# A change to a kernel

A Trainium2 kernel in raw Bass. Each change is traced through the code before it is run; then its result is given, and at the end why.

## The inputs

From the reference program:

~~~python
kernel_name = 'mk_xattn_ffn_d2_seqx_r4_6f47c1'
~~~

The reference program's inputs, by name, type and shape:

~~~text
x: float32 [16, 256, 512]
ctx_2048: float32 [16, 256, 512]
L0_xattn_Wi: float32 [1536, 16]
L0_xattn_bi: float32 [16]
L0_xattn_Wf: float32 [1536, 16]
L0_xattn_bf: float32 [16]
L0_xattn_ln_scale: float32 [512]
L0_ffn_gate_weight: float32 [32, 512]
L0_ffn_gate_up_proj: float32 [32, 384, 512]
L0_ffn_down_proj: float32 [32, 512, 192]
L0_ffn_merge_groups: int32 [32]
L0_ffn_dominant_experts: int32 [8]
L1_xattn_ssm_kernel: float32 [32, 512]
L1_xattn_D: float32 [32]
L1_ffn_gate_w: float32 [512, 7]
L1_ffn_expert_bias: float32 [7]
L1_ffn_shared_w1: float32 [1, 512, 512]
L1_ffn_shared_w2: float32 [1, 256, 512]
L1_ffn_routed_w1: float32 [7, 512, 512]
L1_ffn_routed_w2: float32 [7, 256, 512]
~~~

## The kernel

This version passes the check below. Parts that the changes do not touch are left out, as marked.

~~~python
import itertools
from contextlib import ExitStack
import concourse.bass as bass
from concourse import mybir
F32 = mybir.dt.float32
BF16 = mybir.dt.bfloat16
I32 = mybir.dt.int32
U32 = mybir.dt.uint32
F32R = mybir.dt.float32r
ALU = mybir.AluOpType
ACT = mybir.ActivationFunctionType
AX = mybir.AxisListType.X
P = 128
BANK = 512
class Queue:
    def __init__(self, engine, step):
        self.run, self.step, self.steps, self.passed = engine, step, 0, {}
    def wait_ge(self, sem, value):
        if value > self.passed.get(id(sem), 0):
            self.run.wait_ge(sem, value)
            self.passed[id(sem)] = value
    def settle(self, ins):
        ins.then_inc(self.step, 1)
        self.steps += 1
        self.wait_ge(self.step, self.steps)
class Banks:
    def __init__(self, filled, emptied):
        self.filled, self.emptied = filled, emptied
        self.count, self.place = [0] * len(filled), {}
    def plan(self, key, bank):
        self.place[key] = (bank, self.count[bank])
        self.count[bank] += 1
    def at(self, *key):
        bank, n = self.place[key]
        return bank, self.filled[bank], self.emptied[bank], n
# ... lines 36 to 48 left out
def build_program(nc, io, shapes):
    B, S, D = shapes["x"]
    T = B * S
    KT = D // P
    NH = shapes["bi"][0]
    DH = D // NH
    NE, NG = shapes["gate_weight"][0], shapes["dominant"][0]
    FI = shapes["down_t"][1]
    CH, L = shapes["ssm"]
    HR = S // CH
    ER = shapes["gate_w"][1]
    FF = shapes["shared_w2"][0]
    CAP = max(1, int(1.0 * T / ER))
    TOKT = T // P
    ST = S // P
    BLK = 4
    NB = BLK * P
    EPS_LN, EPS_X = 1e-5, 1e-6
# ... lines 67 to 69 left out
    JH = GH * FI // P
    NV = NH * VW
    QUADS = NH // 4
    ROW = D + 8
    SPAD = -(-CAP // 8) * 8
    main = ExitStack()
    with main:
        named = {}
        def signal(name):
            if name not in named:
                named[name] = main.enter_context(nc.semaphore(name))
            return named[name]
# ... lines 82 to 85 left out
        sp = Queue(nc.sync, signal("sp_step"))
        psum = main.enter_context(nc.psum_tensor("psum", [P, 8 * BANK], F32))
        bank_t = [psum[:, i * BANK:(i + 1) * BANK] for i in range(8)]
        banks = Banks([signal(f"bank{i}_filled") for i in range(8)], [signal(f"bank{i}_emptied") for i in range(8)])
        x2_d = nc.dram_tensor("x2_scratch", [T, D], F32)
        q3_d = nc.dram_tensor("xn3_t_scratch", [D, T], F32)
        xn2_d = nc.dram_tensor("xn2_scratch", [T, D], F32)
        x3_d = nc.dram_tensor("x3_scratch", [T, D], F32)
        slots_d = nc.dram_tensor("slots_scratch", [ER * SPAD, D + 8], F32)
        kpad_d = nc.dram_tensor("ssm_padded_scratch", [CH, P - 1 + L + 1], F32)
        def sbuf(ctx, name, shape, dt=F32):
            return ctx.enter_context(nc.sbuf_tensor(name, shape, dt))
        ident = sbuf(main, "ident", [P, P])
        ident_b = sbuf(main, "ident_b", [P, P], BF16)
        minus_half = sbuf(main, "minus_half", [P, 2 * NH])
        bn = sbuf(main, "bn", [P, BLK, 6])
        mv = sbuf(main, "mv", [P, BLK, 2])
        rstd = sbuf(main, "rstd", [P, BLK])
# ... lines 104 to 108 left out
        pool.run.affine_select(out=ident[:, :], in_=ident[:, :], compare_op=ALU.not_equal,
                               fill=1.0, base=0, pattern=[[-1, P]], channel_multiplier=1).then_inc(ident_made, 1)
# ... lines 111 to 126 left out
        def product(out, lhs, rhs, first, last):
            pe.run.matmul(out, lhs[0], rhs[0], start=first, stop=False)
            pe.run.matmul(out, lhs[0], rhs[1], start=False, stop=False)
            return pe.run.matmul(out, lhs[1], rhs[0], start=False, stop=last)
        both = ExitStack()
        with both:
# ... lines 133 to 135 left out
            w_gate = [sb(f"w_gate_{c}", [P, KT, GH * FI], F32R) for c in "hl"]
            w_up = [sb(f"w_up_{c}", [P, KT, GH * FI], F32R) for c in "hl"]
            w_down = [sb(f"w_down_{c}", [P, JH, D], F32R) for c in "hl"]
            of_group = sb("of_group", [3 * NE, NG, FI], BF16)
            sel = sb("sel", [3 * NE, T], BF16)
            xn_t1 = [sb(f"xn_t_{c}", [P, KT, S], F32R) for c in "hl"]
            xn2 = sb("xn2", [P, ST, D])
            th = [sb(f"th{i}", [P, S]) for i in range(2)]
            a_t = [sb(f"a_t_{c}", [P, JH, S], F32R) for c in "hl"]
# ... lines 145 to 156 left out
            def weight_pieces(half, stages):
                for gl in range(GH):
                    v = stages[gl % len(stages)].rearrange("p (k n) -> p k n", k=KT)
                    cols = slice(gl * FI, (gl + 1) * FI)
# ... lines 161 to 197 left out
            def gate_up_pe(b, half, jl, xt):
                cols = slice(jl * P, (jl + 1) * P)
# ... lines 200 to 252 left out
            with one:
# ... lines 254 to 306 left out
                x_moved = [signal(f"x{i}_loaded_then_stored") for i in range(3)]
# ... lines 308 to 423 left out
                def tensor_attention():
                    pe.wait_ge(patterns_made, 4)
                    pe.wait_ge(group_ready, 1)
                    for name, b, *at in order:
# ... lines 428 to 482 left out
                        elif name == "weighted":
# ... lines 484 to 489 left out
                            terms = [(0, 0), (0, 1), (1, 0), (1, 1), (0, 2), (2, 0)]
# ... lines 491 to 884 left out
                def sync_attention():
# ... lines 886 to 913 left out
                    for name, b, *at in order:
# ... lines 915 to 922 left out
                        elif name == "store_x2":
# ... lines 924 to 926 left out
                            sp.run.dma_start(x2v[b], x_t[b % 3][:, :, :]).then_inc(x_moved[b % 3], 16)
                    sp.wait_ge(xn2_stored, 16 * B)
                    for i in range(3):
                        sp.wait_ge(x_moved[i], 32 * len(range(i, B, 3)))
# ... lines 931 to 935 left out
            nc.all_engine_barrier()
            two = ExitStack()
            with two:
# ... lines 939 to 1006 left out
                def scalar_second():
                    for piece, parts_of in weight_pieces(1, stages):
                        act.wait_ge(stage2_loaded[piece % 4], loaded_by(piece, 4))
                        for src, parts in parts_of:
                            act.run.copy(parts[0], src).then_inc(weight_high, 1)
                    for name, b, *at in order2:
                        if name == "turn":
                            for i in range(ST):
                                bank, filled, emptied, n = banks.at(name, b, i)
                                act.wait_ge(filled, n + 1)
                                if b >= 2:
                                    _, gate_filled, _, gate_n = banks.at("gate_up", b - 2, 1, JH - 1)
# ... lines 1019 to 1032 left out
                def vector_second():
                    for piece, parts_of in weight_pieces(1, stages):
                        dve.wait_ge(stage2_loaded[piece % 4], loaded_by(piece, 4))
                        for m, (src, parts) in enumerate(parts_of):
                            dve.wait_ge(weight_high, SPLITS + splits_before(piece) + m + 1)
                            dve.run.tensor_tensor(parts[1], src, parts[0].bitcast(F32), ALU.subtract).then_inc(weight_low, 1)
                    for name, b, *at in order2:
                        if name == "turn":
                            for i in range(ST):
# ... lines 1042 to 1044 left out
                                dve.run.tensor_tensor(xn_t2[b % 2][1][:, :, i * P:(i + 1) * P],
                                                      bank_t[bank].rearrange("p (k n) -> p k n", k=KT),
                                                      xn_t2[b % 2][0][:, :, i * P:(i + 1) * P].bitcast(F32),
                                                      ALU.subtract).then_inc(emptied, 1)
# ... lines 1049 to 1072 left out
                def sync_second():
                    for piece, _ in weight_pieces(1, stages):
# ... lines 1075 to 1077 left out
                    def fetch(b):
                        if b >= B:
                            return
                        if b >= 2:
                            for i in range(ST):
                                bank, filled, emptied, n = banks.at("turn", b - 2, i)
# ... lines 1084 to 1101 left out
                                bank, filled, emptied, n = banks.at(name, b, i)
                                sp.wait_ge(emptied, n + 1)
                            sp.run.dma_start(q3_d[:, b * S:(b + 1) * S].rearrange("(k p) n -> p k n", p=P),
                                             xn3_t[b % 2][:, :, :]).then_inc(q3_stored[b % 2], 16)
                    for i in range(3):
                        sp.wait_ge(xp_moved[i], 32 * len(range(i, B, 3)))
                    for i in range(2):
                        sp.wait_ge(q3_stored[i], 16 * len(range(i, B, 2)))
                tensor_second()
                scalar_second()
                vector_second()
                gpsimd_second()
# ... lines 1114 to 1400 stand in the diff
                return sbuf(ctx, name, shape, dt)
            FT = FF // P
            HALF = SPAD // 2
            N7 = ER * TOKT
            NBLK = T // NB
            NT = -(-SPAD // P)
            BIG = 1 << 20
            PIECES = KT + FT
            w1_raw = sbd("w1_raw", [P, KT, 2 * FF])
            w2_raw = sbd("w2_raw", [P, FT, D])
            w1s = [[sbd(f"w1_{i}_{c}", [P, KT, 2 * FF], F32R) for c in "hl"] for i in range(2)]
            w2s = [[sbd(f"w2_{i}_{c}", [P, FT, D], F32R) for c in "hl"] for i in range(2)]
            sg = [sbd(f"sg{i}", [P, NB]) for i in range(2)]
            pr = sbd("pr", [P, NB])
            at1 = [sbd(f"at_{c}", [P, FT, NB], F32R) for c in "hl"]
            gw = [sbd(f"gw_{c}", [P, KT, ER], F32R) for c in "hl"]
            w_order = [(io["shared_w1"], io["shared_w2"])] + [(io["routed_w1"][e], io["routed_w2"][e]) for e in range(ER)]
# ... lines 1418 to 1431 left out
            def expert_piece_act(n, i):
# ... lines 1433 to 1438 left out
                act.run.copy(parts[0], src).then_inc(expert_high, 1)
            def expert_piece_dve(n, i):
# ... lines 1441 to 1443 left out
                dve.run.tensor_tensor(parts[1], src, parts[0].bitcast(F32), ALU.subtract).then_inc(expert_low, 1)
            def plan_hidden(call, f, half_):
                banks.plan(("hidden", call, f, half_), 2 * f + half_)
            def hidden_pe(call, n, f, half_, c0, w, xt):
# ... lines 1448 to 1450 left out
                cols = slice(half_ * FF + f * P, half_ * FF + (f + 1) * P)
# ... lines 1452 to 1459 left out
            def hidden_split_act(call, f, c0, w, at_, out_key):
# ... lines 1461 to 1465 left out
                act.run.copy(at_[0][:, f, c0:c0 + w], pr[:, 0:w]).then_inc(hidden_high, 1)
            def hidden_dve(call, f, c0, w, at_):
# ... lines 1468 to 1472 left out
                dve.run.tensor_tensor(pr[:, 0:w], sg[f][:, 0:w], bank_t[bank][:, 0:w], ALU.mult).then_inc(emptied, 1)
                dve.wait_ge(emptied, m + 1)
                dve.wait_ge(hidden_high, call * FT + f + 1)
                dve.run.tensor_tensor(at_[1][:, f, c0:c0 + w], pr[:, 0:w], at_[0][:, f, c0:c0 + w].bitcast(F32),
                                      ALU.subtract).then_inc(hidden_low, 1)
            tok = ExitStack()
            with tok:
# ... lines 1480 to 1500 left out
                base = sbd("base", [P, ER], ctx=tok)
# ... lines 1502 to 1531 left out
                def shared_sections():
                    section = [("tile", 1, j) for j in range(BLK)]
                    for blk in range(NBLK):
                        n = blk * BLK + BLK
                        for s in range(2 * FT + 1):
# ... lines 1537 to 1540 left out
                            turned = s < BLK and n + s < TOKT
# ... lines 1542 to 1627 left out
                def tile_split_act(run, i):
# ... lines 1629 to 1631 left out
                    if run == 0 and blk >= 2:
                        _, f_, _, m = banks.at("logits", blk - 2)
                        act.wait_ge(f_, m + 1)
                    elif run == 1 and blk < 2:
                        _, f_, _, m = banks.at("logits", NBLK - 2 + blk)
                        act.wait_ge(f_, m + 1)
                    elif run == 1:
                        _, f_, _, m = banks.at("hidden", blk - 2, FT - 1, 0)
# ... lines 1640 to 1673 left out
                def vector_shared():
# ... lines 1675 to 1693 left out
                    def count(limit, op, into):
# ... lines 1695 to 1707 left out
                    for name, *at in order3:
# ... lines 1709 to 1778 left out
                        elif name == "out_add":
# ... lines 1780 to 1784 left out
                            dve.run.tensor_tensor(x3i[i % 3][:, :], x3i[i % 3][:, :], bank_t[bank], ALU.add).then_inc(emptied, 1)
# ... lines 1786 to 1804 left out
                def sync_shared():
                    sp.run.dma_start(gw_raw[:, :, :], io["gate_w"].rearrange("(k p) n -> p k n", p=P)).then_inc(gate_loaded, 16)
                    sp.run.dma_start(eb[:, :], io["expert_bias"].rearrange("(a n) -> a n", a=1).broadcast_to([P, ER])
                                     ).then_inc(gate_loaded, 16)
                    for name, *at in order3:
                        if name == "weights" and at[1] == 0:
                            load_expert(at[0])
                        elif name == "out":
# ... lines 1813 to 1815 left out
                            sp.run.dma_start(x3i[i % 3][:, :], x3_d[i * P:(i + 1) * P, :]).then_inc(x3_moved[i % 3], 16)
                        elif name == "out_add":
# ... lines 1818 to 1820 left out
                            sp.run.dma_start(io["out"][i * P:(i + 1) * P, :], x3i[i % 3][:, :]).then_inc(x3_moved[i % 3], 16)
                    for i in range(3):
                        sp.wait_ge(x3_moved[i], 32 * len(range(i, TOKT, 3)))
                    sp.wait_ge(scattered, 16 * 2 * TOKT)
# ... lines 1825 to 1839 left out
            nc.all_engine_barrier()
            ex_ = ExitStack()
            with ex_:
# ... lines 1843 to 1891 left out
                def scalar_experts():
                    for name, e, i in order4:
                        if name == "turn":
# ... lines 1895 to 1897 left out
                            if e >= 2:
                                _, f_, _, m_ = banks.at("hidden", NBLK + 2 * (e - 2) + 1, FT - 1, 0)
                                act.wait_ge(f_, m_ + 1)
                            act.run.copy(xte[e % 2][0][:, :, i * P:i * P + n], turned_view(bank, n)).then_inc(slots_high, 1)
# ... lines 1902 to 1908 left out
                def vector_experts():
                    for name, e, i in order4:
                        if name == "turn":
# ... lines 1912 to 1915 left out
                            dve.run.tensor_tensor(xte[e % 2][1][:, :, i * P:i * P + n], turned_view(bank, n),
                                                  xte[e % 2][0][:, :, i * P:i * P + n].bitcast(F32), ALU.subtract).then_inc(emptied, 1)
# ... lines 1918 to 1922 left out
                        elif name == "routed":
# ... lines 1924 to 1928 left out
                            dve.run.tensor_scalar(yg[i % 3][0:n, :], bank_t[bank][0:n, :], xg[q][0:n, D + 1 + e:D + 2 + e], None,
                                                  ALU.mult).then_inc(emptied, 1)
                def gpsimd_experts():
                    for name, e, i in order4:
                        if name == "routed":
# ... lines 1934 to 1939 left out
                            pool.run.indirect_dma_start(
                                out=io["out"][:, :],
                                out_offset=bass.IndirectOffsetOnAxis(ap=xg[q][0:n, D:D + 1].bitcast(U32), axis=0),
                                in_=yg[i % 3][0:n, :], in_offset=None, bounds_check=T + P - 1, oob_is_err=True,
                                compute_op=ALU.add).then_inc(out_added[i % 3], 16)
# ... lines 1945 to 1962 left out
                scalar_experts()
                vector_experts()
                gpsimd_experts()
                sync_experts()
        nc.all_engine_barrier()
def kernel(**inputs):
    import numpy as np
    import concourse.bacc as bacc
    from concourse.bass_utils import run_bass_kernel_spmd
    a = {k: np.asarray(v) for k, v in inputs.items()}
    B, S, D = a["x"].shape
    T = B * S
# ... lines 1975 to 1984 stand in the diff
        "gate_weight_t": np.ascontiguousarray(a["L0_ffn_gate_weight"].T),
        "gate_up_t": np.ascontiguousarray(a["L0_ffn_gate_up_proj"].transpose(0, 2, 1)),
        "down_t": np.ascontiguousarray(a["L0_ffn_down_proj"].transpose(0, 2, 1)),
        "merge": a["L0_ffn_merge_groups"], "dominant": a["L0_ffn_dominant_experts"],
        "ssm": a["L1_xattn_ssm_kernel"], "skip": a["L1_xattn_D"],
        "gate_w": a["L1_ffn_gate_w"], "expert_bias": a["L1_ffn_expert_bias"],
        "shared_w1": a["L1_ffn_shared_w1"][0], "shared_w2": a["L1_ffn_shared_w2"][0],
        "routed_w1": a["L1_ffn_routed_w1"], "routed_w2": a["L1_ffn_routed_w2"],
    }
    arrays = {k: np.ascontiguousarray(v) for k, v in arrays.items()}
    nc = bacc.Bacc("TRN2", target_bir_lowering=False, num_devices=1)
    io = {k: nc.dram_tensor("in_" + k, list(v.shape), mybir.dt.from_np(v.dtype), kind="ExternalInput").ap()
          for k, v in arrays.items()}
    io["out"] = nc.dram_tensor("out_x", [T + 128, D], F32, kind="ExternalOutput").ap()
    shapes = {k: v.shape for k, v in arrays.items()}
    shapes["x"] = (B, S, D)
    shapes["gate_weight"] = a["L0_ffn_gate_weight"].shape
    build_program(nc, io, shapes)
    r = run_bass_kernel_spmd(nc, [{"in_" + k: v for k, v in arrays.items()}], core_ids=[0])
    return r.results[0]["out_x"][:T].reshape(B, S, D)
~~~

## The check

Each version is built for the chip and then run in the instruction-level simulator with its race detector on. The run must end, and the outputs must be finite and agree with the reference within bounds. A version can fail by a data race, a semaphore race, a deadlock, NaN or inf, wrong values, a read of memory that it has not written, or a refusal by the build. The simulator fills memory that was never written with NaN and refuses most reads of bytes that still belong to an earlier tile. The race detector takes semaphore waits and drains, with what follows from them, as order. Queue order serves between TensorE's matmuls and transposes, except in the row-tile case below; on another engine it does not order a compute instruction's write after an earlier compute instruction's read, whatever the distance. It also counts as data races, when nothing orders them, two engines on one PSUM bank and 32-partition quadrant, reads included; two matmuls from different row tiles of one tiling mode into one bank and quadrant; and two Pool instructions in which different Q7 cores both read or both write the same 16 partitions, the cores being counted from each operand's start partition. A wait on an engine's compute instruction covers its earlier compute instructions. Most reads of SBUF or PSUM bytes last written under another tensor's name are refused, padding included.

## Change 1, to the kernel above

~~~diff
--- before.py
+++ after.py
@@ -1114,287 +1114,306 @@
                 sync_second()
             nc.all_engine_barrier()
         late = main.enter_context(ExitStack())
-        store = sbuf(late, "store", [P, max(KT * T, TOKT * ROW)])
-        rows = store[:, 0:TOKT * ROW].rearrange("p (t c) -> p t c", c=ROW)
+        rows = sbuf(late, "rows", [P, TOKT, ROW])
         HB = B // 2
+        KB = KT * HB
         NP_ = HR * (HR // 2) + HR // 2
-        EARLY = 4
-        units = ([(h, 0) for h in range(EARLY)] + [(h, i) for h in range(EARLY, CH) for i in range(2)]
-                 + [(h, 1) for h in range(EARLY)])
-        uses = [h for n, (h, i) in enumerate(units) if n == 0 or units[n - 1][0] != h]
-        use_of = list(itertools.accumulate(int(n > 0 and units[n - 1][0] != h) for n, (h, i) in enumerate(units)))
-        N = len(units)
-        last_unit = {use_of[n]: n for n in range(N)}
+        UG = CH // 2
+        N = 2 * CH
+        NG_ = N // 2
+        TILES = TOKT // BLK
         cc = ExitStack()
         with cc:
             def sbc(name, shape, dt=F32):
                 return sbuf(cc, name, shape, dt)
-            cr = store[:, 0:KT * T].rearrange("p (k n) -> p k n", k=KT)
-            qo = sbc("qo", [P, KT, T])
-            toep_raw = [sbc(f"toep_raw{i}", [P, L]) for i in range(2)]
-            toep = [[sbc(f"toep{i}_{c}", [P, L], F32R) for c in "hl"] for i in range(2)]
-            kxs = [sbc(f"kx{i}", [P, KT * HB, 12]) for i in range(2)]
-            kv_raw = [sbc(f"kv_raw{i}", [P, KT * HB, NP_]) for i in range(2)]
-            kv = [[sbc(f"kv{i}_{c}", [P, KT * HB, NP_], F32R) for c in "hl"] for i in range(2)]
-            qx = sbc("qx", [P, KT, HB, 16])
-            yf = [sbc(f"yf{i}", [P, KT, HB, HR, HR]) for i in range(2)]
+            q_half = [sbc(f"q_half{i}", [P, KT, HB * S]) for i in range(2)]
+            toep = [sbc(f"toep{i}", [P, L]) for i in range(3)]
+            kx = [sbc(f"kx{i}", [P, 2 * KB, 12]) for i in range(2)]
+            kv = [sbc(f"kv{i}", [P, 2 * KB, NP_]) for i in range(2)]
+            qx = [sbc(f"qx{i}", [P, 2, KB, 16]) for i in range(2)]
+            yx = [sbc(f"yx{i}", [P, KB, 11 * 4]) for i in range(2)]
+            terms = [sbc(f"terms{i}", [P, KB, HR, HR]) for i in range(2)]
             fill = sbc("fill", [P, ROW])
             less_mean = sbc("less_mean", [P, BLK])
-            xl3 = [sbc(f"xl3_{i}", [P, 2, D]) for i in range(3)]
-            xl3 += [y[:, :, :, :, :].rearrange("p k b d j -> p (k b d j)")[:, i * 2 * D:(i + 1) * 2 * D].rearrange(
-                "p (t c) -> p t c", t=2) for y in yf for i in range(KT * HB * HR * HR // (2 * D))]
-            NX = len(xl3)
-            G = TOKT // 2
-            ct = io["ctx_rev"].rearrange("(k p) n -> p k n", p=P)
+            x_own = sbc("x_own", [P, BLK, D])
+            x_late = [a[:, :, :].rearrange("p n c -> p (n c)")[:, 0:BLK * D].rearrange("p (t c) -> p t c", t=BLK)
+                      for a in kv]
+            x_late += [a[:, :, :, :].rearrange("p n j c -> p (n j c)").rearrange("p (t c) -> p t c", t=BLK) for a in terms]
+            HT = TILES // 2
+            xl_of = [x_own[:, :, :]] * HT + x_late
             qd = q3_d[:, :].rearrange("(k p) n -> p k n", p=P)
-            x2p = x2_d[:, :].rearrange("(g t p) d -> g p t d", p=P, t=2)
-            x3p = x3_d[:, :].rearrange("(g t p) d -> g p t d", p=P, t=2)
+            x2p = x2_d[:, :].rearrange("(g t p) d -> g p t d", p=P, t=BLK)
+            x3p = x3_d[:, :].rearrange("(g t p) d -> g p t d", p=P, t=BLK)
             fill_zeroed = signal("fill_zeroed")
             fill_made = signal("fill_made")
             fill_stored = signal("fill_stored")
-            context_loaded = [signal(f"context_loaded{i}") for i in range(2)]
+            kx_loaded = [signal(f"kx_loaded{i}") for i in range(2)]
             query_loaded = [signal(f"query_loaded{i}") for i in range(2)]
-            toep_loaded = [signal(f"toep_loaded{i}") for i in range(2)]
-            toep_high = signal("toep_high")
-            toep_low = signal("toep_low")
-            extended = signal("rows_extended")
+            toep_loaded = [signal(f"toep_loaded{i}") for i in range(3)]
+            squared = signal("pairs_squared")
             multiplied = signal("pairs_multiplied")
-            pairs_high = signal("pairs_high")
-            pairs_low = signal("pairs_low")
             convolved = signal("convolved")
-            unfolded = signal("unfolded")
+            copied = signal("convolved_copied")
+            near_done = signal("near_terms_done")
+            crossed = signal("crossed_terms_done")
             windowed = signal("query_windowed")
-            summed = signal("pairs_summed")
-            rows_moved = [signal(f"rows{i}_loaded_then_stored") for i in range(NX)]
+            summed = signal("terms_summed")
+            turned = signal("tokens_turned")
+            tiles_added = signal("tokens_added")
+            own_moved = signal("x_own_loaded_then_stored")
+            late_moved = [signal(f"x_late{i}_loaded_then_stored") for i in range(HT)]
             row_norm_variance = signal("row_norm_variance")
+            row_norm_scale = signal("row_norm_scale")
             row_norm_inverse = signal("row_norm_inverse")
             row_normalised = signal("row_normalised")
             numbered = signal("rows_numbered")
-            for g in range(G):
-                for j in range(2):
-                    banks.plan(("residual", g, j), (2 * g + j) % 4)
-            splits_at = [n for n in range(N) if (n == 0 or use_of[n] != use_of[n - 1]) and use_of[n] + 1 < len(uses)]
+            turns = []
+            for n in range(N):
+                turns.append(("unit", n))
+                if n >= CH and (n - CH) % (CH // HT) == 2:
+                    turns.append(("tiles", (n - CH) // (CH // HT)))
+            turns += [("tiles", HT + r) for r in range(HT)]
+            set_of = {turn: i % 2 for i, turn in enumerate(turns)}
+            before_of = {turn: (turns[i - 2] if i >= 2 else None) for i, turn in enumerate(turns)}
+            def x_moved(r):
+                return (own_moved, 32 * r) if r < HT else (late_moved[r - HT], 0)
+            def set_4d(turn):
+                s = set_of[turn]
+                return psum[:, s * KT * BANK:(s + 1) * KT * BANK].rearrange("p (n c) -> p n c", c=64)
+            def window(tile, offset, steps):
+                return bass.AP(tile.tensor, tile.offset + offset, [list(tile.ap[0])] + steps)
             def tensor_convolution():
-                for n in range(N):
-                    u = use_of[n]
-                    w = toep[u % 2]
-                    pe.wait_ge(toep_low, u + 1)
-                    pe.wait_ge(pairs_low, n + 1)
-                    pe.wait_ge(unfolded, n - 1)
-                    for o in range(KT):
-                        t = bank_t[(n % 2) * KT + o]
-                        for k in range(o + 1):
-                            ins = product(t[:, 0:HB * NP_], [p[:, (o - k) * P:(o - k + 1) * P] for p in w],
-                                          [p[:, k * HB:(k + 1) * HB, :].rearrange("p b c -> p (b c)") for p in kv[n % 2]],
-                                          k == 0, k == o)
-                    ins.then_inc(convolved, 1)
-                pe.wait_ge(summed, N)
-                pe.wait_ge(unfolded, N)
-                for g in range(G):
-                    for j in range(2):
-                        bank, filled, emptied, m = banks.at("residual", g, j)
-                        pe.wait_ge(emptied, m)
-                        c = (2 * g + j) * P
-                        for k in range(KT):
-                            ins = pe.run.transpose(bank_t[bank][:, k * P:(k + 1) * P], qo[:, k, c:c + P], ident[:, :])
-                        ins.then_inc(filled, 1)
+                for turn in turns:
+                    kind, n = turn
+                    old = before_of[turn]
+                    if old and old[0] == "unit":
+                        pe.wait_ge(copied, old[1] + 1)
+                        pe.wait_ge(near_done, old[1] + 1)
+                    elif old:
+                        pe.wait_ge(tiles_added, old[1] + 1)
+                    if kind == "unit":
+                        g, w = n // 2, toep[n % 3]
+                        pe.wait_ge(toep_loaded[n % 3], 16 * (n // 3 + 1))
+                        pe.wait_ge(squared, g + 1)
+                        pe.wait_ge(multiplied, g + 1)
+                        for o in range(KT):
+                            out = bank_t[set_of[turn] * KT + o].rearrange("p (b c) -> p b c", c=64)[:, :, 0:NP_]
+                            for k in range(o + 1):
+                                pairs = kv[g % 2][:, n % 2 * KB + k * HB:n % 2 * KB + (k + 1) * HB, :]
+                                ins = pe.run.matmul(out, w[:, (o - k) * P:(o - k + 1) * P], pairs, start=(k == 0), stop=(k == o))
+                        ins.then_inc(convolved, 1)
+                    else:
+                        half, r = n // HT, n % HT
+                        pe.wait_ge(summed, CH * (half + 1))
+                        for j in range(BLK):
+                            c = (r * BLK + j) * P
+                            for k in range(KT):
+                                ins = pe.run.transpose(bank_t[set_of[turn] * KT + j][:, k * P:(k + 1) * P],
+                                                       q_half[half][:, k, c:c + P], ident[:, :])
+                        ins.then_inc(turned, 1)
             def scalar_convolution():
-                def toep_split(u):
-                    act.wait_ge(toep_loaded[u % 2], 16 * (u // 2 + 1))
-                    if u >= 2:
-                        act.wait_ge(convolved, last_unit[u - 2] + 1)
-                    act.run.copy(toep[u % 2][0][:, :], toep_raw[u % 2][:, :]).then_inc(toep_high, 1)
-                def extend_rows(n):
-                    h, half = units[n]
-                    c = cr[:, :, half * HB * S:(half + 1) * HB * S].rearrange("p k (b h i) -> p k b h i", b=HB, i=HR)
-                    x = kxs[n % 2][:, :, :].rearrange("p (k b) i -> p k b i", k=KT)
-                    act.wait_ge(context_loaded[half], 16 * KT)
-                    act.wait_ge(multiplied, n - 1)
-                    act.run.copy(x[:, :, :, 0:HR], c[:, :, :, h, :])
-                    act.run.copy(x[:, :, :, HR:12], c[:, :, :, h, 0:4]).then_inc(extended, 1)
-                def split_products(n):
-                    act.wait_ge(multiplied, n + 1)
-                    act.wait_ge(convolved, n - 1)
-                    act.run.copy(kv[n % 2][0][:, :, :], kv_raw[n % 2][:, :, :]).then_inc(pairs_high, 1)
-                def unfold(n):
-                    f = yf[n % 2]
-                    y = psum[:, (n % 2) * KT * BANK:(n % 2 + 1) * KT * BANK].rearrange("p (o c) -> p o c", o=KT)[
-                        :, :, 0:HB * NP_].rearrange("p o (b c) -> p o b c", b=HB)
+                def prepare(g):
+                    half, h = g // UG, 2 * (g % UG)
+                    act.wait_ge(kx_loaded[g % 2], 16 * (g // 2 + 1))
+                    act.wait_ge(convolved, 2 * (g - 1))
+                    near = kv[g % 2][:, :, 0:4 * HR].rearrange("p n (i d) -> p n i d", d=4)
+                    act.run.activation(near[:, :, :, 0], kx[g % 2][:, :, 0:HR], ACT.Square).then_inc(squared, 1)
+                    act.wait_ge(query_loaded[half], 16 * KT)
+                    act.wait_ge(crossed, 2 * (g - 1))
+                    act.wait_ge(near_done, 2 * (g - 1))
+                    q = q_half[half][:, :, :].rearrange("p k (b n) -> p (k b) n", b=HB)[:, :, h * HR:(h + 2) * HR].rearrange(
+                        "p n (u i) -> p u n i", u=2)
+                    act.run.copy(qx[g % 2][:, :, :, 0:HR], q)
+                    act.run.copy(qx[g % 2][:, :, :, HR:15], q[:, :, :, 0:HR - 1]).then_inc(windowed, 1)
+                def copy_unit(n):
+                    y = set_4d(("unit", n))
                     act.wait_ge(convolved, n + 1)
-                    act.wait_ge(summed, n - 1)
-                    act.run.copy(f[:, :, :, 0:4, :].rearrange("p o b d j -> p o b (d j)"), y[:, :, :, 0:32])
-                    for c in range(2):
-                        act.run.copy(f[:, :, :, 4, 4 * c:4 * c + 4], y[:, :, :, 32:36])
-                    for d in range(5, 8):
-                        c = 8 - d
-                        act.run.copy(f[:, :, :, d, 0:c], y[:, :, :, c * 8 + d:c * 8 + 8])
-                        ins = act.run.copy(f[:, :, :, d, c:8], y[:, :, :, c * 8:c * 8 + 8 - c])
-                    ins.then_inc(unfolded, 1)
-                def normalise(g):
-                    act.wait_ge(row_norm_inverse, g + 1)
-                    act.wait_ge(summed, N)
-                    act.wait_ge(pairs_low, N)
+                    act.wait_ge(crossed, n - 1)
+                    act.run.copy(yx[n % 2][:, :, 12:44], y[:, :, 0:4 * HR])
+                    act.run.copy(yx[n % 2][:, :, 0:12], y[:, :, 20:4 * HR]).then_inc(copied, 1)
+                def normalise(r):
+                    act.wait_ge(row_norm_inverse, r + 1)
                     act.wait_ge(numbered, 1)
-                    for j in range(2):
-                        i = g % 2 * 2 + j
-                        ins = act.run.activation(rows[:, 2 * g + j, 0:D], xl3[g % NX][:, j, :], ACT.Identity,
-                                                 bias=less_mean[:, i:i + 1])
-                    act.settle(ins)
-                    for j in range(2):
-                        i = g % 2 * 2 + j
-                        ins = act.run.activation(rows[:, 2 * g + j, 0:D], rows[:, 2 * g + j, 0:D], ACT.Identity,
-                                                 scale=rstd[:, i:i + 1])
+                    for j in range(BLK):
+                        ins = act.run.activation(rows[:, r * BLK + j, 0:D], xl_of[r][:, j, :], ACT.Identity,
+                                                 bias=less_mean[:, j:j + 1], scale=rstd[:, j:j + 1])
                     ins.then_inc(row_normalised, 1)
-                toep_split(0)
-                extend_rows(0)
-                extend_rows(1)
-                split_products(0)
-                extend_rows(2)
-                for n in range(N + 1):
-                    if n + 1 < N:
-                        split_products(n + 1)
-                    if n > 0:
-                        unfold(n - 1)
-                    if n + 3 < N:
-                        extend_rows(n + 3)
-                    if n in splits_at:
-                        toep_split(use_of[n] + 1)
-                for g in range(G):
-                    normalise(g)
+                prepare(0)
+                for turn in turns:
+                    kind, n = turn
+                    if kind == "unit":
+                        if n % 2 == 0 and n // 2 + 1 < NG_:
+                            prepare(n // 2 + 1)
+                        copy_unit(n)
+                        if n >= CH and (n - CH) % (CH // HT) == 5:
+                            normalise((n - CH) // (CH // HT))
+                    elif n >= HT:
+                        normalise(n)
             def vector_convolution():
                 dve.run.memset(fill[:, :], 0.0).then_inc(fill_zeroed, 1)
-                def toep_split(u):
-                    dve.wait_ge(toep_loaded[u % 2], 16 * (u // 2 + 1))
-                    dve.wait_ge(toep_high, u + 1)
-                    dve.run.tensor_tensor(toep[u % 2][1][:, :], toep_raw[u % 2][:, :], toep[u % 2][0][:, :].bitcast(F32),
-                                          ALU.subtract).then_inc(toep_low, 1)
-                def sum_pairs(n):
-                    h, half = units[n]
-                    f = yf[n % 2]
-                    qv = qo[:, :, half * HB * S:(half + 1) * HB * S].rearrange("p k (b h i) -> p k b h i", b=HB, i=HR)
-                    dve.wait_ge(query_loaded[half], 16 * KT)
-                    dve.run.tensor_copy(qx[:, :, :, 0:8], qv[:, :, :, h, :])
-                    dve.settle(dve.run.tensor_copy(qx[:, :, :, 8:15], qv[:, :, :, h, 0:7]))
-                    dve.wait_ge(unfolded, n + 1)
-                    base = qx[:, :, :, :]
-                    win = bass.AP(base.tensor, base.offset, [list(base.ap[0]), [16, KT * HB], [1, 8], [1, 8]])
-                    fv = f[:, :, :, :, :].rearrange("p o b d j -> p (o b) d j")
-                    dve.settle(dve.run.tensor_tensor(fv, fv, win, ALU.mult))
-                    dve.run.tensor_reduce(qv[:, :, :, h, :], f[:, :, :, :, :].rearrange("p o b d j -> p o b j d"),
-                                          AX, ALU.add).then_inc(summed, 1)
-                    dve.wait_ge(summed, n + 1)
-                def add_residual(g):
-                    x = xl3[g % NX]
-                    for j in range(2):
-                        bank, filled, emptied, m = banks.at("residual", g, j)
-                        dve.wait_ge(filled, m + 1)
-                        dve.wait_ge(rows_moved[g % NX], 32 * (g // NX) + 16)
-                        dve.run.tensor_tensor(x[:, j, :], x[:, j, :], bank_t[bank], ALU.add).then_inc(emptied, 1)
-                    dve.wait_ge(emptied, m + 1)
-                    s = slice(g % 2 * 2, g % 2 * 2 + 2)
-                    dve.wait_ge(row_normalised, g - 1)
-                    for j in range(2):
-                        ins = dve.run.bn_stats(bn[:, g % 2 * 2 + j, :], x[:, j, :])
+                def near_terms(n):
+                    g = n // 2
+                    y = set_4d(("unit", n))
+                    q = qx[g % 2][:, n % 2, :, :]
+                    f = terms[n % 2][:, :, :, :]
+                    dve.wait_ge(convolved, n + 1)
+                    dve.wait_ge(windowed, g + 1)
+                    dve.wait_ge(summed, n - 1)
+                    dve.run.tensor_tensor(f[:, :, :, 0:4], y[:, :, 0:4 * HR].rearrange("p n (i d) -> p n i d", d=4),
+                                          window(q, 0, [[16, KB], [1, HR], [1, 4]]), ALU.mult)
+                    far = y[:, :, 4 * HR:NP_]
+                    dve.run.tensor_tensor(window(f, 4, [[HR * HR, KB], [4 * HR, 2], [HR, 4]]),
+                                          far.unsqueeze(2).broadcast_to([P, KB, 2, 4]),
+                                          window(q, 4, [[16, KB], [4, 2], [1, 4]]), ALU.mult).then_inc(near_done, 1)
+                def sum_terms(n):
+                    half, h = n // CH, n % CH
+                    dve.wait_ge(near_done, n + 1)
+                    dve.wait_ge(crossed, n + 1)
+                    q = q_half[half][:, :, :].rearrange("p k (b n) -> p (k b) n", b=HB)[:, :, h * HR:(h + 1) * HR]
+                    dve.run.tensor_reduce(q, terms[n % 2][:, :, :, :], AX, ALU.add).then_inc(summed, 1)
+                def add_residual(r):
+                    x = xl_of[r]
+                    moved, count = x_moved(r)
+                    dve.wait_ge(turned, r + 1)
+                    dve.wait_ge(moved, count + 16)
+                    for j in range(BLK):
+                        ins = dve.run.tensor_tensor(x[:, j, :], x[:, j, :], bank_t[set_of["tiles", r] * KT + j], ALU.add)
+                    ins.then_inc(tiles_added, 1)
+                def statistics(r):
+                    dve.wait_ge(tiles_added, r + 1)
+                    dve.wait_ge(row_normalised, r)
+                    for j in range(BLK):
+                        ins = dve.run.bn_stats(bn[:, j, :], xl_of[r][:, j, :])
                     dve.settle(ins)
-                    for j in range(2):
-                        ins = dve.run.bn_aggr(mv[:, g % 2 * 2 + j, :], bn[:, g % 2 * 2 + j, :])
+                    for j in range(BLK):
+                        ins = dve.run.bn_aggr(mv[:, j, :], bn[:, j, :])
                     dve.settle(ins)
-                    dve.run.tensor_scalar(less_mean[:, s], mv[:, s, 0], -1.0, None, ALU.mult)
-                    dve.run.tensor_scalar(rstd[:, s], mv[:, s, 1], EPS_LN, None, ALU.add).then_inc(row_norm_variance, 1)
-                toep_split(0)
-                for n in range(N + 1):
-                    if n > 0:
-                        sum_pairs(n - 1)
-                    if n in splits_at:
-                        toep_split(use_of[n] + 1)
-                for g in range(G):
-                    add_residual(g)
+                    dve.run.tensor_scalar(less_mean[:, :], mv[:, :, 0], -1.0, None, ALU.mult)
+                    dve.run.tensor_scalar(rstd[:, :], mv[:, :, 1], EPS_LN, None, ALU.add).then_inc(row_norm_variance, 1)
+                for turn in turns:
+                    kind, n = turn
+                    if kind == "unit":
+                        near_terms(n)
+                        if n > 0:
+                            sum_terms(n - 1)
+                        if n >= CH and (n - CH) % (CH // HT) == 3:
+                            statistics((n - CH) // (CH // HT))
+                        if n == N - 1:
+                            sum_terms(n)
+                    else:
+                        add_residual(n)
+                        if n >= HT:
+                            statistics(n)
             def gpsimd_convolution():
                 pool.wait_ge(fill_zeroed, 1)
                 pool.run.iota(fill[:, D:D + 1].bitcast(I32), pattern=[[0, 1]], base=T, channel_multiplier=1).then_inc(fill_made, 1)
-                def pair_products(n):
-                    kx = kxs[n % 2]
-                    pool.wait_ge(extended, n + 1)
-                    pool.wait_ge(pairs_low, n - 1)
-                    base = kx[:, :, :]
-                    near = bass.AP(base.tensor, base.offset, [list(base.ap[0]), [12, KT * HB], [1, 4], [1, HR]])
-                    out = kv_raw[n % 2][:, :, 0:4 * HR].rearrange("p n (d i) -> p n d i", d=4)
-                    pool.run.tensor_tensor(out, kx[:, :, 0:HR].unsqueeze(2).broadcast_to([P, KT * HB, 4, HR]), near, ALU.mult)
-                    pool.run.tensor_tensor(kv_raw[n % 2][:, :, 4 * HR:], kx[:, :, 0:4], kx[:, :, 4:8], ALU.mult
-                                           ).then_inc(multiplied, 1)
-                def split_products(n):
-                    raw, (hi, lo) = kv_raw[n % 2], kv[n % 2]
-                    pool.wait_ge(pairs_high, n + 1)
-                    pool.wait_ge(multiplied, n + 1)
-                    pool.run.tensor_tensor(lo[:, :, :], raw[:, :, :], hi[:, :, :].bitcast(F32), ALU.subtract).then_inc(pairs_low, 1)
-                for n in range(2):
-                    pair_products(n)
-                split_products(0)
-                for n in range(N):
-                    if n + 2 < N:
-                        pair_products(n + 2)
-                    if n + 1 < N:
-                        split_products(n + 1)
-                pool.wait_ge(extended, N)
+                def pair_products(g):
+                    k, out = kx[g % 2][:, :, :], kv[g % 2][:, :, :]
+                    pool.wait_ge(kx_loaded[g % 2], 16 * (g // 2 + 1))
+                    pool.wait_ge(convolved, 2 * (g - 1))
+                    pool.run.tensor_tensor(window(out, 1, [[NP_, 2 * KB], [4, HR], [1, 3]]),
+                                           k[:, :, 0:HR].unsqueeze(3).broadcast_to([P, 2 * KB, HR, 3]),
+                                           window(k, 1, [[12, 2 * KB], [1, HR], [1, 3]]), ALU.mult)
+                    pool.run.tensor_tensor(out[:, :, 4 * HR:NP_], k[:, :, 0:4], k[:, :, 4:8], ALU.mult).then_inc(multiplied, 1)
+                def crossed_terms(n):
+                    g = n // 2
+                    pool.wait_ge(copied, n + 1)
+                    pool.wait_ge(windowed, g + 1)
+                    pool.wait_ge(summed, n - 1)
+                    pool.run.tensor_tensor(window(terms[n % 2][:, :, :, :], 5, [[HR * HR, KB], [HR, HR], [1, 3]]),
+                                           window(yx[n % 2][:, :, :], 3, [[44, KB], [4, HR], [3, 3]]),
+                                           window(qx[g % 2][:, n % 2, :, :], 5, [[16, KB], [1, HR], [1, 3]]),
+                                           ALU.mult).then_inc(crossed, 1)
+                def inverse(r):
+                    pool.wait_ge(row_norm_variance, r + 1)
+                    pool.run.tensor_tensor(rstd[:, :], rstd[:, :], minus_half[:, 0:BLK], ALU.pow).then_inc(row_norm_scale, 1)
+                    pool.wait_ge(row_norm_scale, r + 1)
+                    pool.run.tensor_tensor(less_mean[:, :], less_mean[:, :], rstd[:, :], ALU.mult).then_inc(row_norm_inverse, 1)
+                pair_products(0)
                 pool.run.iota(rows[:, :, D:D + 1].bitcast(I32), pattern=[[P, TOKT], [0, 1]], base=0,
                               channel_multiplier=1).then_inc(numbered, 1)
-                for g in range(G):
-                    s = slice(g % 2 * 2, g % 2 * 2 + 2)
-                    pool.wait_ge(row_norm_variance, g + 1)
-                    pool.run.tensor_tensor(rstd[:, s], rstd[:, s], minus_half[:, 0:2], ALU.pow).then_inc(row_norm_inverse, 1)
+                for turn in turns:
+                    kind, n = turn
+                    if kind == "unit":
+                        if n % 2 == 0 and n // 2 + 1 < NG_:
+                            pair_products(n // 2 + 1)
+                        crossed_terms(n)
+                        if n >= CH and (n - CH) % (CH // HT) == 4:
+                            inverse((n - CH) // (CH // HT))
+                    elif n >= HT:
+                        inverse(n)
             def sync_convolution():
-                def fetch_toep(u):
-                    if u >= 2:
-                        sp.wait_ge(toep_low, u - 1)
-                    row = kpad_d[uses[u]:uses[u] + 1, :]
-                    sp.run.dma_start(toep_raw[u % 2][:, :], bass.AP(row.tensor, row.offset, [[1, P], [1, L]])
-                                     ).then_inc(toep_loaded[u % 2], 16)
-                fetch_toep(0)
-                for half in range(2):
+                def fetch_pairs(g):
+                    if g >= 2:
+                        sp.wait_ge(squared, g - 1)
+                        sp.wait_ge(multiplied, g - 1)
+                    sp.run.dma_start(kx[g % 2][:, :, :], io["ctx_pairs"][g].rearrange("p (n c) -> p n c", c=12)
+                                     ).then_inc(kx_loaded[g % 2], 16)
+                def fetch_toep(n):
+                    if n >= N:
+                        return
+                    if n >= 3:
+                        sp.wait_ge(convolved, n - 2)
+                    row = kpad_d[n % CH:n % CH + 1, :]
+                    sp.run.dma_start(toep[n % 3][:, :], bass.AP(row.tensor, row.offset, [[1, P], [1, L]])
+                                     ).then_inc(toep_loaded[n % 3], 16)
+                def fetch_queries(half):
                     cols = slice(half * HB * S, (half + 1) * HB * S)
                     for k in range(KT):
-                        sp.run.dma_start(cr[:, k, cols], ct[:, k, cols]).then_inc(context_loaded[half], 16)
-                    for k in range(KT):
-                        sp.run.dma_start(qo[:, k, cols], qd[:, k, cols]).then_inc(query_loaded[half], 16)
-                    if half == 0:
-                        fetch_toep(1)
+                        sp.run.dma_start(q_half[half][:, k, :], qd[:, k, cols]).then_inc(query_loaded[half], 16)
+                def fetch_x2(r):
+                    moved, count = x_moved(r)
+                    if 0 < r < HT:
+                        sp.wait_ge(moved, count)
+                        sp.wait_ge(row_normalised, r)
+                    elif HT <= r < HT + 2:
+                        sp.wait_ge(convolved, N)
+                    elif r >= HT + 2:
+                        sp.wait_ge(summed, N)
+                    sp.run.dma_start(xl_of[r], x2p[r]).then_inc(moved, 16)
+                def store_x3(r):
+                    moved, count = x_moved(r)
+                    sp.wait_ge(tiles_added, r + 1)
+                    sp.run.dma_start(x3p[r], xl_of[r]).then_inc(moved, 16)
+                fetch_pairs(0)
+                fetch_toep(0)
+                fetch_queries(0)
+                fetch_toep(1)
+                fetch_pairs(1)
+                fetch_toep(2)
                 fills = 0
                 for n in range(N):
-                    if n in splits_at and use_of[n] + 2 < len(uses):
-                        fetch_toep(use_of[n] + 2)
-                    if n == 2 * EARLY:
+                    if n == 4:
+                        fetch_queries(1)
+                    if n == 8:
                         sp.wait_ge(fill_made, 1)
                         for s0 in range(0, ER * SPAD, P):
                             m = min(P, ER * SPAD - s0)
                             sp.run.dma_start(slots_d[s0:s0 + m, :], fill[0:m, :]).then_inc(fill_stored, 16)
                             fills += 1
                         sp.run.dma_start(io["out"][T:T + P, :], fill[:, 0:D]).then_inc(fill_stored, 16)
-                def fetch_x2(g):
-                    if g < G:
-                        if 3 <= g < NX:
-                            sp.wait_ge(summed, N)
-                        if g >= NX:
-                            sp.wait_ge(rows_moved[g % NX], 32 * (g // NX))
-                            sp.wait_ge(row_normalised, g - NX + 1)
-                        sp.run.dma_start(xl3[g % NX][:, :, :], x2p[g]).then_inc(rows_moved[g % NX], 16)
-                for g in range(NX):
-                    fetch_x2(g)
-                for g in range(G + 1):
-                    if g < G:
-                        bank, filled, emptied, m = banks.at("residual", g, 1)
-                        sp.wait_ge(emptied, m + 1)
-                        sp.run.dma_start(x3p[g], xl3[g % NX][:, :, :]).then_inc(rows_moved[g % NX], 16)
-                    if g > 0:
-                        fetch_x2(g + NX - 1)
+                    if n % 2 == 0 and n // 2 + 2 < NG_:
+                        fetch_pairs(n // 2 + 2)
+                    fetch_toep(n + 3)
+                    if n >= CH - 1:
+                        m, p = divmod(n - CH, CH // HT)
+                        if p == CH // HT - 1 and m + 1 < HT:
+                            fetch_x2(m + 1)
+                        if p == 4:
+                            store_x3(m)
+                for r in range(HT, TILES):
+                    fetch_x2(r)
+                for r in range(HT, TILES):
+                    store_x3(r)
                 sp.wait_ge(fill_stored, 16 * (fills + 1))
-                for i in range(NX):
-                    sp.wait_ge(rows_moved[i], 32 * len(range(i, G, NX)))
+                sp.wait_ge(own_moved, 32 * HT)
+                for moved in late_moved:
+                    sp.wait_ge(moved, 32)
             tensor_convolution()
             scalar_convolution()
             vector_convolution()
             gpsimd_convolution()
             sync_convolution()
-        nc.all_engine_barrier()
         dd = ExitStack()
         with dd:
             def sbd(name, shape, dt=F32, ctx=dd):
@@ -1975,10 +1994,12 @@
     NH = a["L0_xattn_bi"].shape[0]
     ctx = a["ctx_2048"].reshape(T, D)
     ctx_t = np.ascontiguousarray(ctx.T)
+    CH = a["L1_xattn_ssm_kernel"].shape[0]
+    pairs = ctx_t.reshape(D // 128, 128, 2, B // 2, CH // 2, 2, S // CH)[:, ::-1].transpose(2, 4, 1, 5, 0, 3, 6)
     arrays = {
         "x": a["x"].reshape(T, D),
         "ctx_t": ctx_t,
-        "ctx_rev": np.ascontiguousarray(ctx_t.reshape(D // 128, 128, T)[:, ::-1, :]).reshape(D, T),
+        "ctx_pairs": np.concatenate([pairs, pairs[..., 0:4]], axis=-1).reshape(CH, 128, -1),
         "ctx_v": np.concatenate([ctx.reshape(T, NH, D // NH), np.ones((T, NH, 1), ctx.dtype)], axis=2).reshape(T, -1),
         "w_if": np.concatenate([a["L0_xattn_Wi"], a["L0_xattn_Wf"]], axis=1),
         "bi": a["L0_xattn_bi"], "bf": a["L0_xattn_bf"], "ln_scale": a["L0_xattn_ln_scale"],
~~~

### Trace

1. Hunks, in the diff's order.
 - Buffers: `store` becomes `rows`. `cr`, `qo` and the high/low splits go. `q_half`, `toep` (3), `kx`, `kv`, `qx`, `yx`, `terms`, `x_own` and the views `x_late` come in.
 - Turns: all eight PSUM banks are used in two sets of four through `set_of`. The `banks.plan` entries for "residual" go.
 - PE: plain F32 matmuls for 64 units and transposes for the tile turns.
 - ACT: squares, query windows, a copy of each unit, normalise.
 - DVE: near terms straight from PSUM, sums, residual, statistics.
 - Pool: pair products, crossed terms, inverse.
 - SP: new fetch and store order.
 - The barrier after the convolution is removed.
 - Host: `ctx_rev` becomes `ctx_pairs`.

2. Sizes. `product`'s views and `[P, KT*P]` transposes into one bank give D = 512 and KT = 4. `set_4d` has 4·512/64 = 32 groups, which must equal KB = KT·HB, so HB = 8 and B = 16. `yx` has 44 = 12 + 32 columns, so HR = 8 and NP_ = 36. `xl_of` needs HT = 4 late views, so TILES = 8, TOKT = 32, T = 4096, S = 256, CH = 32, N = 64, NG_ = 32.

3. Host layout. `pairs` has axes half, group, partition, u, k, b, i. Each of 32 groups holds 128 rows of 2·4·8·12 = 768 values. `kx` is 64·12 = 768, and its index u·32 + k·8 + b matches `n % 2 * KB + k * HB`. This agrees.

4. SBUF space. From `rows` on: 66560 + q_half 65536 + toep 6144 + kx 6144 + kv 18432 + qx 8192 + yx 11264 + terms 16384 + fill 2080 + less_mean 16 + x_own 8192 = 208944 bytes. The visible main tiles add 512 + 256 + 96 + 32 + 16 = 912, plus `minus_half` (8·NH bytes). That is about 209.9 thousand of about 212,800, leaving roughly 3 KiB. Lines 104 to 108 are left out, so the last bytes cannot be added, but no overflow shows.

5. Are all 64 places of `terms` written? Near writes d = 0..3. The far write at `window(f, 4, [[64,KB],[32,2],[8,4]])` gives d = 4 for i = 0..7. Pool's `window(..., 5, [[64,KB],[8,8],[1,3]])` gives d = 5..7. All are written. For crossed, the source index 3 + 4i + 3e should be pair (i−3+e, 3−e), that is 12 + 4(i−3+e) + 3−e = 3 + 4i + 3e. It matches, and `yx[..., 0:12]` holds pair rows 5..7 for the wrap. The largest query index is 5 + 7 + 2 = 14, inside the 15 columns written.

6. Operand legality. Pool's operands are `kx`, `kv`, `yx`, `qx`, `terms`, all SBUF, so its lack of PSUM access is respected. Each DVE `tensor_tensor` that reads PSUM has one PSUM input. The matmul output is `[P, 8, 36]` inside one 512-column bank, with `start` at k = 0.

7. Do the rings deadlock? At n = 0, ACT has done `prepare(0)`; `prepare(1)` waits `convolved >= 0` and `crossed >= 0`, then `copy_unit(0)` waits `convolved >= 1`. PE unit 0 needs `squared >= 1` and `multiplied >= 1`, both issued. At n = 36, `store_x3(0)` needs `tiles_added >= 1`; PE tile 0 follows unit 34 and needs `summed >= 32`, which DVE supplies at n = 32. `fetch_x2(1)` at SP n = 39 needs `row_normalised >= 1`, which ACT supplies at n = 37, with toep fetched through unit 41. At the end, tiles 4 to 7 each wait for the turn two back. No cycle appears.

8. PSUM reuse by PE: unit n waits for
 `pe.wait_ge(copied, old[1] + 1)` and `pe.wait_ge(near_done, old[1] + 1)`.
So both readers of unit n−2 finish before the set is overwritten. PE against its readers is ordered here.

9. That wait names two readers, which raises a question: are those readers kept apart from each other? ACT:
 `act.wait_ge(convolved, n + 1)`, `act.wait_ge(crossed, n - 1)`, then `act.run.copy(yx[n % 2][:, :, 12:44], y[:, :, 0:4 * HR])`.
DVE:
 `dve.wait_ge(convolved, n + 1)`, `dve.wait_ge(windowed, g + 1)`, `dve.wait_ge(summed, n - 1)`, then `tensor_tensor(f[...], y[:, :, 0:4 * HR]..., ALU.mult)`.
Both `y` are `set_4d(("unit", n))`: four banks, all 128 partitions.

10. Unit 0 by hand. PE raises `convolved` to 1 over banks 0 to 3. ACT has `crossed >= -1`, so it reads banks 0 to 3. DVE has `windowed >= 1` from `prepare(0)`, which ACT issued before `copy_unit(0)`, and `summed >= -1`; it reads banks 0 to 3. DVE never waits on `copied`, and ACT's copy of unit 0 waits on no DVE event of unit 0. Nothing orders the two reads.

11. Could a later trip be ordered by transitivity? Middle trip n = 10, g = 5: ACT's `crossed >= 9` covers Pool's unit 8, and `prepare(6)` gives `near_done >= 10`, units 0 to 9. DVE's `summed >= 9` covers unit 8, and `windowed >= 6` comes from `prepare(5)`, issued at n = 8. Neither reaches the other's access of unit 10. For n = 63 ACT has `crossed >= 62` and DVE `summed >= 62`; the same gap remains. The passing code read this PSUM from ACT alone (`unfold`), so the overlap is new.

12. The Trainium skill's PSUM page says two different engines on one bank and 32-partition quadrant at once collide, ScalarE read against VectorE read included, with wrong data and an error. The check counts it as a data race. The second DVE read of `far` meets the same unordered ACT copies.

13. The removed barrier. In the last turns PE has waited only for `tiles_added >= 6`, while DVE still reads tiles 6 and 7 in all eight banks. ACT's `normalise(7)` may still read `terms[1]` and write `rows` when SP goes on, since SP's final waits cover `tiles_added` and stores but not `row_normalised >= 8`. Whether the next section's first instructions wait for something later lies partly in left-out lines, so this is a possible second race of the same class, not relied on.

14. Slots and output: `sp.wait_ge(fill_stored, ...)` precedes the SP loads that feed routing, so the filling DMAs look ordered ahead of scatters that depend on those loads.

15. Weighing. The build, deadlock and arithmetic checks close on the printed lines, with space the least certain. The unordered ACT and DVE reads of the same four banks occur from unit 0 on every schedule and are met first; the missing barrier comes later and is only possible. Forecast: a data race report on PSUM between `copy_unit` and `near_terms`.

Verdict before the run: it fails with a data race (chance of passing: 4 in 100).

### Result

The version failed with a data race.

~~~text
PsumBankConflict: PSUM bank conflict (core 0): Activation READ(psum) and the earlier DVE READ(psum) both use PSUM bank 0, partitions 0-31, and nothing orders them: the earlier instruction is DVE instruction #2330 and engine Activation is only synchronized with DVE instructions through #2328.
Prior Instruction I-25814 : DVE TensorTensor out=[dt.float32@terms0_set+4:[[2048, 128], [8, 256]]] in=[dt.float32@psum_set+32:[[4096, 128], [64, 32], [0, 2], [1, 4]], dt.float32@qx0_set+4:[[1024, 128], [16, 32], [1, 8]]] op=AluOpType.mult  update:S[near_terms_done]++1
Current Instruction I-25395 : ACT TensorCopy wait:S[convolved]>=1 out=[dt.float32@yx0_set+12:[[1408, 128], [44, 32], [1, 32]]] in=[dt.float32@psum_set:[[4096, 128], [64, 32], [1, 32]]] 
  F
~~~

## Trying a fix

Steps 9 to 12 found it: DVE #2330 is the `far` multiply behind `near_terms_done`; Activation, covering DVE only through #2328, makes `copy_unit(0)`'s read of bank 0. One reader must wait for the other. Step 13's missing barrier is the same slip: likely nothing else orders its readers.

~~~diff
--- before.py
+++ after.py
@@ -1258,4 +1258,5 @@
                     f = terms[n % 2][:, :, :, :]
                     dve.wait_ge(convolved, n + 1)
+                    dve.wait_ge(copied, n + 1)
                     dve.wait_ge(windowed, g + 1)
                     dve.wait_ge(summed, n - 1)
@@ -1415,4 +1416,5 @@
             gpsimd_convolution()
             sync_convolution()
+        nc.all_engine_barrier()
         dd = ExitStack()
         with dd:
~~~

`copied` rises after both ACT copies of unit n, so both DVE reads follow them. ACT needs only `near_done` and `crossed` up to n before `copy_unit(n)`, all from earlier units, so no cycle appears. The restored barrier closes PSUM, `rows` and the reused SBUF against the next section, whose bank counts no longer see the convolution. No space is added. The remaining risk is a numeric or ordering fault that the early stop hid. Chance of passing: 86 in 100.

The patched version passed the check.

The pass confirms the order between `copy_unit` and `near_terms`; the patched version was not run on a chip. The patch cures the fault, giving up the overlap of the two reads. By the printed waits, an ACT wait for `near_done` to reach n + 1 at the start of `copy_unit(n)` would mend it too. The barrier hunk guessed at left-out lines, undoes that deletion and is not proven alone. "ACT needs only" is false: `act.wait_ge(convolved, n + 1)` counts unit n itself, and `prepare` and `normalise` wait for more.

## Why change 1 failed

The deciding rule goes by bank and 32-partition quadrant, reads included, so disjoint columns do not help. It stands in the check and in the Trainium skill's PSUM page. Before the change a single engine read the convolution's PSUM, so no second reader had to be ordered. By that page, a chip would raise the collision error and mostly return wrong data where the two reads overlap in time in one bank and quadrant (not run).

The trace in hindsight. The forecast was right. Steps 9 and 10 decided it, and step 12 gave the rule. Three details elsewhere are loose and change nothing. Step 6 lists Pool's operands incompletely: `inverse` also uses `rstd`, `less_mean` and `minus_half`, and the two `iota` calls write `fill` and `rows`. These are in SBUF too. In step 7, `fetch_toep(n + 3)` at n = 39 stands before `fetch_x2(1)`, so toep is issued through unit 42 by then, not 41. In step 8, the set's former user is the turn two back, which is unit n−2 only where no tile turn comes between. Recounted, the listed buffers in step 4 do total 208944 bytes, and 912 more for the main tiles leaves about 3,000 before `minus_half` and the omitted lines. The result settles that doubt for the failing version, which built and reached the race detector. Step 13, on the removed barrier, rested on left-out lines; the patched version restores `nc.all_engine_barrier()`, so it does not have that possible fault, and no run shows whether the missing barrier alone would fail.

To carry over. When a change makes a second engine read a PSUM bank and quadrant that another engine reads, check that the two readers are ordered against each other, and not only that the next matmul waits for both.
